# A change to a kernel

A Trainium2 kernel in raw Bass. Each change is traced through the code before it is run; then its result is given, and at the end why.

## The inputs

From the reference program:

~~~python
kernel_name = 'mk_lm_tower_d1_tok_ids512_r4_189e75'
~~~

The reference program's inputs, by name, type and shape:

~~~text
x: int32 [128, 128]
L0_tok_weight: float32 [12500, 128]
L0_tok_num_value: int32 [12500]
L0_tok_is_num: bool [12500]
L0_attn_Wq: float32 [128, 512]
L0_attn_Wkv: float32 [128, 1024]
L0_attn_scale: float32 [8]
L0_attn_mix_pre: float32 [8, 8]
L0_attn_mix_post: float32 [8, 8]
L0_attn_Wout: float32 [512, 128]
L0_attn_bout: float32 [128]
L0_ffn_Wr_sp: float32 [128, 8]
L0_ffn_br_sp: float32 [8]
L0_ffn_Wr_fq: float32 [128, 8]
L0_ffn_br_fq: float32 [8]
L0_ffn_Ws1: float32 [128, 512]
L0_ffn_bs1: float32 [512]
L0_ffn_Ws2: float32 [512, 128]
L0_ffn_bs2: float32 [128]
L0_ffn_W1_sp: float32 [8, 128, 512]
L0_ffn_b1_sp: float32 [8, 512]
L0_ffn_W2_sp: float32 [8, 512, 128]
L0_ffn_b2_sp: float32 [8, 128]
L0_ffn_W1_fq: float32 [8, 128, 512]
L0_ffn_b1_fq: float32 [8, 512]
L0_ffn_W2_fq: float32 [8, 512, 128]
L0_ffn_b2_fq: float32 [8, 128]
~~~

## The kernel

This version passes the check below. Parts that the changes do not touch are left out, as marked.

~~~python
from contextlib import ExitStack
import concourse.bass as bass
from concourse import mybir
F32 = mybir.dt.float32
F32R = mybir.dt.float32r
BF16 = mybir.dt.bfloat16
I32 = mybir.dt.int32
U8 = mybir.dt.uint8
ALU = mybir.AluOpType
ACT = mybir.ActivationFunctionType
X_AXIS = mybir.AxisListType.X
P = 128
VOCAB, D = 12500, 128
B, N = 128, 128
TILES = B * N // P
H, DH = 8, 64
HD = H * DH
HC = HD // P
# ... lines 19 to 21 left out
ROWS = E * CAP
BANKS = 2
RE = BANKS * E
EPS = 1e-5
# ... lines 26 to 30 left out
PI_BELOW = 3.1415925
HEAD = 8
ZERO_ROWS = 10
FILLS = ROWS // P // ZERO_ROWS
DROPPED = 1 << 20
# ... lines 36 to 41 stand in the diff
RING = EACH
BATCH = 8
LATE = TILES - 2 * BATCH
VR = VOCAB // P
REST = VOCAB - VR * P
VS = VR + 1
VC = 8
CHUNKS = -(-VS // VC)
def need(eng, sem, count, most=None):
    if isinstance(count, int):
        if most is not None:
            count = min(count, most)
        if count <= 0:
            return
    eng.wait_ge(sem, count)
def need_apart(eng, sem, count):
    need(eng, sem, count)
    if not isinstance(count, int):
        eng.nop(nofuse=True)
class Chain:
    def __init__(self, eng, sem):
        self.eng, self.sem, self.n, self.at = eng, sem, 0, None
    def inc(self, ins):
        self.n += 1
        ins.then_inc(self.sem, 1)
    def wait(self, apart=False):
        if self.at is None:
            self.eng.wait_ge(self.sem, self.n)
        else:
            i, first, per, before = self.at
            self.eng.wait_ge(self.sem, i * per + (self.n - first * per))
            if apart:
                self.eng.nop(nofuse=True)
    def __call__(self, ins):
        self.inc(ins)
        self.wait()
    def enter(self, i, first, per):
        self.at = (i, first, per, self.n)
    def leave(self, rounds):
        _, _, per, before = self.at
        assert self.n - before == per, (self.n - before, per)
        self.n = before + per * rounds
        self.at = None
def pipelined(eng, step, body, first, last, lead, end, chain=None, per=0):
# ... lines 86 to 100 left out
def build(nc, x, weight, num_value, is_num, Wq, Wkv, scale, mix_pre, mix_post, Wout, bout,
# ... lines 102 to 104 left out
    sent = [nc.dram_tensor(f"sent_{b}", (ROWS, WIDE), F32).ap() for b in ("sp", "fq")]
    turned = nc.dram_tensor("turned", (TILES // 4, P, 4 * P), F32).ap()
    answers = [nc.dram_tensor(f"answers_{b}", (B * N, D), F32).ap() for b in ("sp", "fq")]
    with ExitStack() as whole:
        def keep(name, shape, dt=F32):
            return whole.enter_context(nc.sbuf_tensor(name, shape, dt))
        ident = keep("ident", [P, P])
        h_sb = keep("h_sb", [P, TILES * D])
        ids = keep("ids", [P, B], I32)
        gates = keep("gates", [P, TILES * BANKS])
        x2 = keep("x2", [P, 16, WIDE])
        to_row = [keep(f"to_row{k}", [P, BATCH * BANKS], I32) for k in range(2)]
# ... lines 117 to 122 stand in the diff
        with ExitStack() as s:
            zeros = s.enter_context(nc.sbuf_tensor("zeros", [P, ZERO_ROWS, WIDE], F32))
            s_zeroed = s.enter_context(nc.semaphore("s_zeroed"))
            C = RouterConstants(lambda n, shape, dt=F32: s.enter_context(nc.sbuf_tensor(n, shape, dt)))
            mats = {n: s.enter_context(nc.sbuf_tensor(n, [P, H * D], F32R))
                    for n in ("M_hi", "M_lo", "N_hi", "N_lo")}
            masked = [s.enter_context(nc.sbuf_tensor(f"masked{k}", [P, H * N], F32)) for k in range(2)]
            off_diag = s.enter_context(nc.sbuf_tensor("off_diag", [P, N], I32))
# ... lines 131 to 142 stand in the diff
        self.power, self.var = sb("power", [P, 8]), sb("var", [P, 8])
        self.wr, self.br_b, self.bout_b = sb("wr", [P, RE]), sb("br_b", [P, RE]), sb("bout_b", [P, D])
        self.tri = sb("tri", [P, P], BF16)
        self.ones = sb("ones", [P, P], BF16)
        self.rank, self.rank_i = sb("rank", [P, E]), sb("rank_i", [P, E], I32)
        self.chosen = sb("chosen", [P, (BATCH + 1) * RE], BF16)
        self.carry = sb("carry", [P, RE])
        self.mv1 = [sb(f"mv1_{k}", [P, 4, 2]) for k in range(2)]
# ... lines 151 to 157 left out
def load_expert(sp, weights, e, slot, sem):
# ... lines 159 to 166 left out
    for dst, one in zip((slot.w1[:, :], slot.b1_c[:, :], slot.w2[:, :, :], slot.b2_b[:, :]), src):
        sp.dma_start(dst, one, allow_slow_non_contiguous=True).then_inc(sem, 16)
def split_expert(nc, dve, slot, s_hi, s_lo, count):
    nc.vector.tensor_copy(slot.w1_hi[:, :], slot.w1[:, :]).then_inc(s_hi, 1)
    dve.wait_ge(s_hi, count)
    nc.vector.tensor_tensor(slot.w1_lo[:, :], slot.w1[:, :], slot.w1_hi[:, :].bitcast(F32), ALU.subtract).then_inc(s_lo, 1)
def setup(nc, x, weight, num_value, is_num, Wq, Wkv, scale, mix_pre, mix_post, Wout,
# ... lines 174 to 180 left out
    with ExitStack() as s:
        def sb(name, shape, dt=F32):
            return s.enter_context(nc.sbuf_tensor(name, shape, dt))
        def pb(name, width):
            return s.enter_context(nc.psum_tensor(name, [P, width], F32))
        def sem(name):
            return s.enter_context(nc.semaphore(name))
# ... lines 188 to 220 left out
        S = {n: sem("s_" + n) for n in names}
# ... lines 222 to 228 left out
        def _(pool):
# ... lines 230 to 238 left out
            rows = freq_i[:, :].rearrange("q (r d) -> q r d", r=VC)
# ... lines 240 to 291 left out
        def _(sp):
# ... lines 293 to 323 left out
        def _(act):
# ... lines 325 to 335 left out
            def remix(c):
                for g in range(H):
                    ins = nc.scalar.activation(mixed[:, HC + c, g * D:(g + 1) * D], mix_src[:, HC + c, :], ACT.Copy,
# ... lines 339 to 377 left out
        def _(pe):
# ... lines 379 to 384 left out
            def angles(c):
# ... lines 386 to 389 left out
                for at in range(0, n * D, 512):
                    w = min(512, n * D - at)
                    ins = nc.tensor.matmul(ps_a[c % 2][:, at:at + w], numT[:, c * P:(c + 1) * P], freq[:, at:at + w],
                                           start=True, stop=True)
                ins.then_inc(S["angle"], 1)
            def turn(k):
# ... lines 396 to 400 left out
                for c in range(HC):
                    src = wq[:, c * P:(c + 1) * P] if k == 0 else wkv[:, (k - 1) * HD + c * P:(k - 1) * HD + (c + 1) * P]
                    ins = nc.tensor.transpose(ps_t[:, c * P:(c + 1) * P], src, ident[:, :])
# ... lines 404 to 415 left out
            def product(w, c, half):
# ... lines 417 to 424 left out
                ins = nc.tensor.matmul(dst, (wkT, wvT)[w][:, c, :], mixed[:, w * HC + c, half * 512:(half + 1) * 512],
# ... lines 426 to 428 left out
            for c in range(4):
                ins = number_rows(c)
# ... lines 431 to 433 left out
            for c in range(4, CHUNKS):
                ins = number_rows(c)
# ... lines 436 to 447 left out
        def _(dve):
# ... lines 449 to 467 left out
            for part_of, whole in ((slice(0, CHUNKS - 1), slice(0, VC)), (slice(CHUNKS - 1, CHUNKS), slice(0, last))):
                n = VC if part_of.start == 0 else last
                src = num_f[:, part_of.start * VC:part_of.start * VC + (part_of.stop - part_of.start) * n].rearrange("p (c r) -> p c r", r=n)
                nc.vector.tensor_tensor(num_hl[:, part_of, whole, 1], src, num_hl[:, part_of, whole, 0].bitcast(F32),
                                        ALU.subtract).then_inc(S["num_f"], 1)
            link.inc(nc.vector.tensor_copy(mask[:, 0:VR], isn[:, 0:VR]))
            link.inc(nc.vector.tensor_copy(mask[:, VR:VS], rest_isn[:, 0:1]))
            link.wait()
            dve.wait_ge(S["weights"], 16 * 7)
            nc.vector.tensor_copy(idx_f[:, :], idx_i[:, :]).then_inc(S["coef"], 1)
            nc.vector.tensor_scalar(mixes[:, 0, :], pre[:, :], sc[:, 0:1], None, ALU.mult).then_inc(S["coef"], 1)
            def reduce(c):
                w = rows_of(c) * D
                a, t, out = ps_a[c % 2][:, 0:w], turns[c % 2][:, 0:w], angle[c % 3][:, 0:w]
                dve.wait_ge(S["whole"], c + 1)
                link(nc.vector.scalar_tensor_tensor(a, t, -TWO_PI_HI, a, ALU.mult, ALU.add))
                nc.vector.scalar_tensor_tensor(out, t, -TWO_PI_LO, a, ALU.mult, ALU.add).then_inc(S["reduced"], 1)
# ... lines 485 to 505 left out
            for half, src in enumerate((ps_t, ps_c)):
                at = slice(half * 512, (half + 1) * 512)
                dve.wait_ge(S["hi"], 2 + half)
                link.inc(nc.vector.tensor_tensor(mats["N_lo"][:, at], src[:, :], mats["N_hi"][:, at].bitcast(F32), ALU.subtract))
            link.wait()
def send(nc, sent, x2, to_row, t, b, sem):
    c = (t % BATCH) * BANKS + b
    nc.gpsimd.indirect_dma_start(
# ... lines 514 to 520 stand in the diff
    with ExitStack() as s:
        def sb(name, shape, dt=F32):
            return s.enter_context(nc.sbuf_tensor(name, shape, dt))
        def pb(name, cols):
            return s.enter_context(nc.psum_tensor(name, [P, cols], F32))
        def sem(name):
            return s.enter_context(nc.semaphore(name))
        chosen, carry, rank, mv1, mv2, var = C.chosen, C.carry, C.rank, C.mv1, C.mv2, C.var
        got_all = sb("got", [P, 8, D])
        got = [got_all[:, k, :] for k in range(8)]
        gi = [sb(f"gi{k}", [P, 4], I32) for k in range(2)]
        x1 = [sb(f"x1_{k}", [P, 2 * D]) for k in range(2)]
        xT_hi = sb("xT_hi", [P, 4, 2 * N], F32R)
        xT_lo = sb("xT_lo", [P, 4, 2 * N], F32R)
        w_hi = [sb(f"w_hi{k}", [P, 2, H, N], F32R) for k in range(2)]
        w_lo = [sb(f"w_lo{k}", [P, 2, H, N], F32R) for k in range(2)]
# ... lines 537 to 545 left out
        rstd = [sb(f"rstd{k}", [P, 8]) for k in range(2)]
# ... lines 547 to 556 left out
        over = sb("over", [P, BATCH * BANKS])
        ps_s = pb("ps_s", H * N)
        ps_ut = pb("ps_ut", H * D)
        ps_w = [pb(f"ps_w{k}", 512) for k in range(2)]
        ps_x = pb("ps_x", 512)
# ... lines 562 to 571 stand in the diff
        s_got = [sem(f"a_got{k}") for k in range(8)]
        s_sent = [sem(f"a_sent{k}") for k in range(8)]
        s_kept = [sem(f"a_kept{k}") for k in range(2)]
        block = s.enter_context(nc.Block(no_gpsimd_drain=True))
        def live(i, k):
            return not isinstance(i, int) or 0 <= BODY * i + k < TILES
        def tile(i, k):
# ... lines 579 to 586 stand in the diff
            return i * (BODY // 4) + k // 4
        def batch(i, k):
            return i * (BODY // BATCH) + k // BATCH
        def landed(i, k):
            return (i * (BODY // 8) + k // 8 + 1) * 16
        @block.sync
        def _(sp):
            load_expert(sp, bank, 0, first, first.loaded)
            W1, b1, W2, _ = shared
            sp.dma_start(bs1_c[:, :], b1.rearrange("(c p) -> p c", p=P), allow_slow_non_contiguous=True).then_inc(S["head_w"], 16)
            for b in range(BANKS):
                z_t = sent[b].rearrange("(p n r) d -> n p (r d)", p=P, r=ZERO_ROWS)
                for n in range(FILLS):
                    sp.wait_ge(S["scored"], b * FILLS + n + 1)
                    sp.dma_start(z_t[n], zeros[:, :, :].rearrange("p r d -> p (r d)")).then_inc(s_zeroed, 16)
            def clear(n):
                a_t = answers[n // CLEARS].rearrange("(p n r) d -> n p r d", p=P, r=CLEAR_ROWS)
                sp.dma_start(a_t[n % CLEARS], zeros[:, 0:CLEAR_ROWS, 0:D]).then_inc(s_cleared, 16)
            for q in range(QUADS):
                sp.wait_ge(S["x2T"], q + 1)
                sp.dma_start(turned[q], x2T[q % 2][:, :]).then_inc(s_kept[q % 2], 16)
                clear(q)
                if q == QUADS - 3:
                    sp.wait_ge(S["x_made"], GROUPS)
                    sp.wait_ge(S["resid"], TILES)
                    sp.dma_start(ws1, W1.rearrange("p (f c) -> p f c", f=FC)).then_inc(S["head_w"], 16)
# ... lines 613 to 618 stand in the diff
            def step(i, k):
                j = k % 4
                if live(i, k - 2):
                    need(pool, S["rtot"], tile(i, k - 1))
                    need(pool, S["turned"], tile(i, k - 3))
                    nc.gpsimd.tensor_tensor(prob[k % 2][:, :].rearrange("p (g j) -> p g j", g=H),
                                            expd[k % 2][:, :].rearrange("p (g j) -> p g j", g=H),
                                            rtotal[k % 2][:, :].unsqueeze(2).to_broadcast([P, H, N]),
                                            ALU.mult).then_inc(S["normed"], 1)
                if live(i, k + 10):
                    if (k + 10) % 4 == 0:
                        q = quad(i, k + 10)
                        if (not isinstance(i, int)) or q >= 2:
                            for b in range(4):
                                pool.wait_ge(s_got[(k + 10 + b) % 8], landed(i, k + 2 + b))
                        link(nc.gpsimd.tensor_copy(gi[((k + 10) // 4) % 2][:, :], ids[:, bass.ds(tile(i, k + 10), 4)]))
                    need(pool, S["x_made"], group(i, k + 2) + 1)
                    need_apart(pool, S["resid"], tile(i, k + 3))
                    nc.gpsimd.indirect_dma_start(
# ... lines 638 to 650 stand in the diff
                    need(pool, S["x2"], group(i, k - 12), GROUPS)
                    if not isinstance(i, int):
                        pool.nop(nofuse=True)
                    m1, m2 = mv1[(k // 4 + 1) % 2], mv2[(k // 4) % 2]
                    link.inc(nc.gpsimd.tensor_scalar(var[:, 0:4], m1[:, :, 1], 1.0, EPS, ALU.mult, ALU.add))
                    link(nc.gpsimd.tensor_scalar(var[:, 4:8], m2[:, :, 1], 1.0, EPS, ALU.mult, ALU.add))
                    nc.gpsimd.tensor_tensor(rstd[(k // 4) % 2][:, :], var[:, :], C.power[:, :], ALU.pow).then_inc(S["rstd"], 1)
                if live(i, k - 20):
                    t = k - 20
                    if isinstance(i, int) and t == 0:
                        pool.wait_ge(s_zeroed, 16 * BANKS * FILLS)
# ... lines 662 to 666 left out
            for k in range(8):
                pool.wait_ge(s_sent[k], TILES // 16 * 64 - 32)
        @block.tensor
        def _(pe):
            def step(i, k):
# ... lines 672 to 674 left out
                    need(pe, S["h1"], tile(i, k - 4), TILES)
# ... lines 676 to 681 left out
                    need(pe, S["h1"], tile(i, k - 4), TILES)
# ... lines 683 to 700 left out
                if live(i, k - 3):
# ... lines 702 to 705 left out
                    mm.then_inc(S["turned"], 1)
                if k % 2 and live(i, k + 3):
# ... lines 708 to 713 left out
                    mm.then_inc(S["x_turned"], 1)
                if live(i, 2 * (k // 2 + 1)):
                    m = k // 2 + 1
                    need(pe, S["xlo"], group(i, 2 * m) + 1)
                    for q in (2 * (k % 2), 2 * (k % 2) + 1):
# ... lines 719 to 725 left out
                        mm.then_inc(S["w_made"], 1)
                if live(i, k - 4):
                    need(pe, S["turn_out"], tile(i, k - 3))
                    need(pe, S["u_out"], tile(i, k - 3))
                    need(pe, S["h1"], tile(i, k - 4))
# ... lines 731 to 737 left out
                    mm.then_inc(S["pv"], 1)
                if live(i, k - 3):
# ... lines 740 to 743 left out
                    for n, (lhs, rhs) in enumerate(((hi, "N_hi"), (hi, "N_lo"), (lo, "N_hi"))):
                        for half in range(2):
                            mm = nc.tensor.matmul(ps_ut[:, half * 512:(half + 1) * 512], lhs,
                                                  mats[rhs][:, half * 512:(half + 1) * 512], start=(n == 0), stop=(n == 2))
                    mm.then_inc(S["u_made"], 1)
                if j == 2 and live(i, k - 10):
                    need(pe, S["x2"], group(i, k - 10) + 2)
                    need(pe, S["xlo"], group(i, k + 2) + 1, GROUPS)
# ... lines 752 to 758 stand in the diff
                        need(pe, S["u_out"], TILES)
                        for b in range(2):
                            c = (n % 2) * 512 + b * P
                            mm = nc.tensor.transpose(ps_ut[:, c:c + P], x1[n % 2][:, b * D:(b + 1) * D], ident[:, :])
                        mm.then_inc(S["head_turned"], 1)
                    if 0 <= n - 1 < HEAD:
                        m = n - 1
                        pe.wait_ge(S["head_xlo"], m + 1)
                        pe.wait_ge(S["copied"], TILES)
# ... lines 768 to 774 left out
                    if 0 <= n - 2 < HEAD:
                        m = n - 2
                        pe.wait_ge(S["head_gelu"], m + 1)
                        need(pe, S["head_out"], m - 1)
                        for b in range(2):
                            for f in range(FC):
# ... lines 781 to 786 stand in the diff
            def step(i, k):
                j = k % 4
                def exps(heads):
                    for g in heads:
                        ins = nc.scalar.activation(expd[(k - 1) % 2][:, g * N:(g + 1) * N],
                                                   masked[(k - 1) % 2][:, g * N:(g + 1) * N], ACT.Exp,
# ... lines 793 to 797 left out
                    need(act, S["pv"], tile(i, k - 5))
# ... lines 799 to 810 left out
                    need(act, S["turned"], tile(i, k - 2))
                    need(act, S["pv"], tile(i, k - 4))
                    nc.scalar.activation(probT[(k - 3) % 2][:, :], ps_ut[:, :], ACT.Copy).then_inc(S["turn_out"], 1)
                if live(i, 2 * (k // 2 + 1)):
                    m = k // 2 + 1
                    for q in (2 * (k % 2), 2 * (k % 2) + 1):
                        need(act, S["w_made"], group(i, 2 * m) * 4 + q + 1)
                        need(act, S["scored"], tile(i, 2 * m) - 2)
                        nc.scalar.activation(w_hi[m % 2][:, :, 2 * q:2 * q + 2, :].rearrange("p b g j -> p g b j"),
                                             ps_w[q % 2][:, :].rearrange("p (g b j) -> p g b j", g=2, b=2),
                                             ACT.Copy).then_inc(S["w_hi"], 1)
                if k % 2 and live(i, k + 3):
                    m = group(i, k + 3)
                    need(act, S["x_turned"], m + 1)
                    need(act, S["u_made"], tile(i, k + 3) - 6)
                    nc.scalar.activation(xT_hi[:, ((k + 3) // 2) % 4, :], ps_x[:, 0:2 * N], ACT.Copy).then_inc(S["xhi"], 1)
                if live(i, k - 1):
                    exps(range(3, 8)).then_inc(S["expd"], 1)
# ... lines 829 to 835 stand in the diff
                        nc.scalar.activation(xT_hi[:, n % 4, :], ps_ut[:, (n % 2) * 512:(n % 2) * 512 + GROUP],
                                             ACT.Copy).then_inc(S["head_xhi"], 1)
                    if 0 <= n - 1 < HEAD:
                        m = n - 1
                        act.wait_ge(S["head_up"], m + 1)
                        act.wait_ge(S["normed"], TILES)
                        need(act, S["head_down"], m - 1)
                        for f in range(FC):
                            ins = nc.scalar.activation(hidden(expd[m % 2], f), hidden(ps_s, f), ACT.Gelu, bias=bs1_c[:, f:f + 1])
                        ins.then_inc(S["head_gelu"], 1)
            pipelined(act, step, BODY, FIRST, LAST, LEAD, END)
        @block.vector
        def _(dve):
            link = Chain(dve, S["chain"])
            def by_expert(t):
# ... lines 851 to 856 stand in the diff
                    need(dve, S["expd"], tile(i, k - 1))
                    need(dve, S["normed"], tile(i, k - 3))
                    nc.vector.reciprocal(rtotal[k % 2][:, :], total[(k - 2) % 4][:, :]).then_inc(S["rtot"], 1)
                if j == 0 and live(i, k - 12):
                    c = (k - 12) % BATCH * RE
                    need(dve, S["logit"], quad(i, k - 12) + 1)
                    nc.vector.tensor_tensor(logits[:, c:c + 4 * RE].rearrange("p (t e) -> p t e", t=4),
                                            ps_o[:, LOGIT_COL + c:LOGIT_COL + c + 4 * RE].rearrange("p (t e) -> p t e", t=4),
                                            C.br_b[:, :].unsqueeze(1).to_broadcast([P, 4, RE]), ALU.add).then_inc(S["logit_out"], 1)
                if k % BATCH == 2 and live(i, k - 18):
                    need(dve, S["cum"], batch(i, k - 18) + 1)
                    nc.vector.tensor_tensor(counts[:, :].rearrange("p (t e) -> p t e", e=RE),
                                            ps_o[:, CUM_COL:CUM_COL + (BATCH + 1) * RE].rearrange("p (t e) -> p t e", e=RE),
                                            carry[:, :].unsqueeze(1).to_broadcast([P, BATCH + 1, RE]), ALU.add).then_inc(S["cum_out"], 1)
# ... lines 871 to 883 left out
                if live(i, 2 * (k // 2 + 1)):
                    m = k // 2 + 1
                    for q in (2 * (k % 2), 2 * (k % 2) + 1):
                        need(dve, S["w_hi"], group(i, 2 * m) * 4 + q + 1)
                        dst, hi = (w[m % 2][:, :, 2 * q:2 * q + 2, :].rearrange("p b g j -> p g b j") for w in (w_lo, w_hi))
                        nc.vector.tensor_tensor(dst, ps_w[q % 2][:, :].rearrange("p (g b j) -> p g b j", g=2, b=2),
                                                hi.bitcast(F32), ALU.subtract).then_inc(S["w_lo"], 1)
                next(route, None)
                if j in (1, 2) and live(i, k - 8 - (j == 1)):
                    t0 = k - 8 - (j == 1)
                    if j == 1:
                        need(dve, S["rstd"], quad(i, k) + 2)
                    need(dve, s_sent[t0 // 2 % 8], i * 64 + t0 // 16 * 64)
                    for b in range(2):
                        t = t0 + b
                        a = ((t // 4) % 2, t % 4)
                        mean, rs = mv2[a[0]][:, a[1], 0:1], rstd[a[0]][:, 4 + a[1]:5 + a[1]]
                        ins = nc.vector.tensor_scalar(x2[:, t % 16, 0:D], h_sb[:, bass.ds(tile(i, t) * D, D)], mean, rs,
                                                      ALU.subtract, ALU.mult)
                    ins.then_inc(S["x2"], 1)
                    if j == 2:
                        q0 = (k - 10) % 16
                        link.inc(nc.vector.tensor_copy(x2[:, q0:q0 + 4, D], C.token[:, bass.ds(tile(i, k - 10), 4)]))
                        n2 = norm2[:, bass.ds(tile(i, k - 10) * 2, 8)].rearrange("p (t c) -> p t c", c=2)
# ... lines 908 to 923 stand in the diff
                if live(i, k - 4):
                    hk = h_sb[:, bass.ds(tile(i, k - 4) * D, D)]
                    need(dve, S["pv"], tile(i, k - 3))
                    need(dve, S["resid"], tile(i, k - 3))
                    nc.vector.tensor_tensor(hk, ps_o[:, 0:D], hk, ALU.add).then_inc(S["h1"], 1)
# ... lines 929 to 938 stand in the diff
                if k % 2 and live(i, k + 3):
                    need(dve, S["xhi"], group(i, k + 3) + 1)
                    c = ((k + 3) // 2) % 4
                    nc.vector.tensor_tensor(xT_lo[:, c, :], ps_x[:, 0:2 * N], xT_hi[:, c, :].bitcast(F32), ALU.subtract).then_inc(S["xlo"], 1)
                if live(i, k - 4):
                    link.wait(apart=True)
                    ins = nc.vector.bn_aggr(mv2[((k - 4) // 4) % 2][:, k % 4, :], stat[4 + j][:, :])
                    if j == 3:
                        ins.then_inc(S["stat2"], 1)
# ... lines 948 to 951 left out
                def head_norm(n):
                    need(dve, S["head_turned"], n - 1)
                    for b in range(2):
                        t = 2 * n + b
                        ins = nc.vector.tensor_scalar(x1[n % 2][:, b * D:(b + 1) * D], h_sb[:, t * D:(t + 1) * D],
                                                      norm2[:, 2 * t:2 * t + 1], norm2[:, 2 * t + 1:2 * t + 2],
                                                      ALU.subtract, ALU.mult)
                    ins.then_inc(S["head_made"], 1)
# ... lines 960 to 966 stand in the diff
                        nc.vector.tensor_copy(ws1_hi, ws1).then_inc(S["head_hi"], 1)
                        head_norm(0)
                        dve.wait_ge(S["head_hi"], 1)
                        link.inc(nc.vector.tensor_tensor(ws1_lo, ws1, ws1_hi.bitcast(F32), ALU.subtract))
                    if n + 1 < HEAD:
                        head_norm(n + 1)
                    if n < HEAD:
                        dve.wait_ge(S["head_xhi"], n + 1)
                        nc.vector.tensor_tensor(xT_lo[:, n % 4, :], ps_ut[:, (n % 2) * 512:(n % 2) * 512 + GROUP],
                                                xT_hi[:, n % 4, :].bitcast(F32), ALU.subtract).then_inc(S["head_xlo"], 1)
                    if 0 <= n - 2 < HEAD:
# ... lines 978 to 980 left out
                        nc.vector.tensor_tensor(h, ps_w[m % 2][:, 0:GROUP], h, ALU.add).then_inc(S["head_out"], 1)
            def router(i, k):
                at = k % BATCH
                if not live(i, k - 16 - at):
                    return
                if at == 0:
# ... lines 987 to 989 left out
                    link.wait()
                    link.inc(nc.vector.tensor_tensor(by_expert(work2), by_expert(logits), over_experts(top), ALU.is_equal))
                    nc.vector.tensor_tensor(by_expert(work), by_expert(logits), over_experts(top), ALU.subtract).then_inc(S["gate_in"], 1)
                    yield
                    link.wait()
                    link.inc(nc.vector.tensor_tensor(by_expert(work2), by_expert(work2),
                                                     rank[:, :].unsqueeze(1).to_broadcast([P, BATCH * BANKS, E]), ALU.mult))
                if at == 1:
                    link.wait()
                    link.inc(nc.vector.tensor_reduce(key[:, :], by_expert(work2), X_AXIS, ALU.max))
                    yield
                    link.wait()
                    nc.vector.tensor_tensor(by_expert(chosen)[:, 0:BATCH * BANKS, :], rank[:, :].unsqueeze(1).to_broadcast([P, BATCH * BANKS, E]),
                                            over_experts(key), ALU.is_equal).then_inc(S["chosen"], 1)
                if at == 2:
# ... lines 1005 to 1008 left out
                    link.wait()
# ... lines 1010 to 1014 left out
                if at == 3:
                    link.wait()
# ... lines 1017 to 1019 left out
                    link.wait()
                    link.inc(nc.vector.scalar_tensor_tensor(slot[:, :], place[:, :], float(CAP), key[:, :], ALU.min, ALU.add))
                    c = tile(i, k - 19) * BANKS
                    link.inc(nc.vector.scalar_tensor_tensor(gates[:, bass.ds(c, BATCH * BANKS)], place[:, :], CAP + 0.5, gate[:, :],
                                                            ALU.is_lt, ALU.mult))
                    yield
                    link.wait()
# ... lines 1027 to 1033 stand in the diff
    BODY = 2 * EACH
    PAIRS = ALL // BODY
# ... lines 1036 to 1049 stand in the diff
        ps_x = [s.enter_context(nc.psum_tensor(f"ex_ps_x{k}", [P, 512], F32)) for k in range(2)]
        ps_h = [s.enter_context(nc.psum_tensor(f"ex_ps_h{k}", [P, FC, G], F32)) for k in range(2)]
        ps_o = [s.enter_context(nc.psum_tensor(f"ex_ps_o{k}", [P, 512], F32)) for k in range(2)]
        S = {n: sem(n) for n in ("turned", "xhi", "xlo", "up", "gelu", "down", "out", "late")}
# ... lines 1054 to 1060 stand in the diff
        def group(i, k):
            return i * BODY + k
        def expert(i, k):
            return i * 2 + k // EACH
        def side(k):
# ... lines 1066 to 1078 left out
        def _(sp):
            bs2 = banks[BANKS][3]
            sp.dma_start(bs2_b[:, :], bs2.rearrange("(o d) -> o d", o=1).to_broadcast([P, D])).then_inc(s_bs2, 16)
            def step(i, k, bank):
                a = k + 4
                if opening(i, a):
                    need(sp, S["w_lo"], expert(i, a) - 1)
                    need_apart(sp, S["down"], group(i, a) - EACH)
# ... lines 1087 to 1093 stand in the diff
                        sp.wait_ge(S["late"], 16 * LATES)
                    src = sent[b][bass.ds((group(i, a) - b * GROUPS) * G, G), :]
                    sp.dma_start(rows[a % RING][:, :, :], src.rearrange("(s p) d -> p s d", p=P)).then_inc(s_in[a % RING], 16)
            looped(sp, step)
            for a in range(BACK):
                at = slice(a % 2 * G, (a % 2 + 1) * G)
                sp.dma_start(xT[a][:, :], turned[(HEAD + a) // 2, :, at]).then_inc(s_x[a], 16)
        @block.tensor
        def _(pe):
            def step(i, k, bank):
                if live(i, k + 1):
                    c, r = (k + 1) % 2, (k + 1) % RING
                    pe.wait_ge(s_in[r], (ring(i, k + 1) + 1) * 16)
# ... lines 1107 to 1109 left out
                    mm.then_inc(S["turned"], 1)
# ... lines 1111 to 1132 left out
        def _(act):
            def step(i, k, bank):
                if live(i, k + 1):
# ... lines 1136 to 1138 left out
                    nc.scalar.activation(xT_hi[c][:, :], ps_x[c][:, 0:G], ACT.Copy).then_inc(S["xhi"], 1)
                if live(i, k):
# ... lines 1141 to 1143 left out
                    for f in range(FC):
                        ins = nc.scalar.activation(hid[c][:, f, :], ps_h[c][:, f, :], ACT.Gelu, bias=slot[side(k)].b1_c[:, f:f + 1])
# ... lines 1146 to 1148 left out
        def _(dve):
# ... lines 1150 to 1160 left out
                    nc.vector.tensor_tensor(xT_lo[c][:, :], ps_x[c][:, 0:G], xT_hi[c][:, :].bitcast(F32), ALU.subtract).then_inc(S["xlo"], 1)
# ... lines 1162 to 1173 left out
        def _(pool):
# ... lines 1175 to 1186 left out
def shared_ffn(nc, first, answers, turned, h_sb, gates, xT, s_x, res, s_scattered, out):
    G = GROUP
    GROUPS = B * N // G - HEAD
    BODY, FIRST, LAST = 4, GROUPS // 4, GROUPS // 4
    ALL = BANKS * EACH * E
    with ExitStack() as s:
        def sb(n, shape, dt=F32):
            return s.enter_context(nc.sbuf_tensor(f"sh_{n}", shape, dt))
        def sem(n):
            return s.enter_context(nc.semaphore(f"sh_{n}"))
# ... lines 1197 to 1203 left out
        ps_h = [s.enter_context(nc.psum_tensor(f"sh_ps_h{k}", [P, FC, G], F32)) for k in range(2)]
        ps_o = [s.enter_context(nc.psum_tensor(f"sh_ps_o{k}", [P, 512], F32)) for k in range(2)]
        S = {n: sem(n) for n in ("xhi", "xlo", "up", "gelu", "down", "half", "part", "out",
                                 "one_back", "one_part", "one_out", "one_put")}
# ... lines 1208 to 1210 left out
        def live(i, k):
            return not isinstance(i, int) or 0 <= BODY * i + k < GROUPS
        def group(i, k):
            return i * BODY + k
        def tile(i, k, b):
            return (group(i, k) + HEAD) * 2 + b
# ... lines 1217 to 1225 left out
        def _(sp):
            def load_x(i, a):
                need(sp, S["xlo"], group(i, a) - BACK + 1)
                q = (i * BODY + HEAD + a) // 2 if isinstance(i, int) else i * (BODY // 2) + (HEAD + a) // 2
                at = slice(a % 2 * G, (a % 2 + 1) * G)
# ... lines 1231 to 1260 left out
        def _(pe):
# ... lines 1262 to 1284 left out
        def _(act):
            def step(i, k):
# ... lines 1287 to 1291 left out
                if live(i, k):
# ... lines 1293 to 1295 left out
                    for f in range(FC):
                        ins = nc.scalar.activation(hid[c][:, f, :], ps_h[c][:, f, :], ACT.Gelu, bias=first.b1_c[:, f:f + 1])
# ... lines 1298 to 1300 left out
        def _(dve):
            def step(i, k):
# ... lines 1303 to 1305 left out
                    nc.vector.tensor_tensor(xT_lo[c][:, :], xT[(k + 1) % BACK][:, :], xT_hi[c][:, :].bitcast(F32), ALU.subtract).then_inc(S["xlo"], 1)
                if live(i, k - 1):
# ... lines 1308 to 1310 left out
                    for b in range(2):
                        t = tile(i, k - 1, b)
                        ins = nc.vector.scalar_tensor_tensor(part[c][:, b, :], back[0][r][:, b, :], gates[:, bass.ds(t * 2, 1)],
# ... lines 1314 to 1316 left out
                    for b in range(2):
                        t = tile(i, k - 1, b)
                        ins = nc.vector.scalar_tensor_tensor(part[c][:, b, :], back[1][r][:, b, :], gates[:, bass.ds(t * 2 + 1, 1)],
# ... lines 1320 to 1356 left out
~~~

## The check

Each version is built for the chip and then run in the instruction-level simulator with its race detector on. The run must end, and the outputs must be finite and agree with the reference within bounds. A version can fail by a data race, a semaphore race, a deadlock, NaN or inf, wrong values, a read of memory that it has not written, or a refusal by the build. The simulator fills memory that was never written with NaN and refuses most reads of bytes that still belong to an earlier tile.

## Change 1, to the kernel above

~~~diff
--- before.py
+++ after.py
@@ -36,6 +36,8 @@
 WIDE = D + 4
 CLEAR_ROWS = 8
 BACK = 4
+AHEAD = 2
+WARM = 24
 CLEARS = B * N // P // CLEAR_ROWS
 GROUP = 2 * P
 EACH = CAP // GROUP
@@ -117,6 +119,8 @@
         norm2 = keep("norm2", [P, TILES * 2])
         s_scattered = [whole.enter_context(nc.semaphore(f"scattered{k}")) for k in range(RING)]
         s_cleared = whole.enter_context(nc.semaphore("s_cleared"))
+        rows = [keep(f"rows{k}", [P, 2, WIDE]) for k in range(RING)]
+        s_in = [whole.enter_context(nc.semaphore(f"rows_in{k}")) for k in range(RING)]
         banks = ((W1_sp, b1_sp, W2_sp, b2_sp), (W1_fq, b1_fq, W2_fq, b2_fq), (Ws1, bs1, Ws2, bs2))
         first = ExpertSlot(keep, 0)
         first.loaded, first.s_hi, first.s_lo = (whole.enter_context(nc.semaphore(n)) for n in ("w_loaded", "w_hi", "w_lo"))
@@ -131,12 +135,12 @@
             setup(nc, x, weight, num_value, is_num, Wq, Wkv, scale, mix_pre, mix_post, Wout,
                   bout, Wr_sp, br_sp, Wr_fq, br_fq, table, sent, ident, ids, mats, masked, off_diag, h_sb, zeros, C, x2)
             attention(nc, banks[0], banks[2], first, C, table, sent, ident, h_sb, ids,
-                      gates, norm2, x2, to_row, mats, masked, off_diag, zeros, s_zeroed, answers, s_cleared, turned)
+                      gates, norm2, x2, to_row, mats, masked, off_diag, zeros, s_zeroed, answers, s_cleared, turned, rows, s_in)
         res = [keep(f"res{k}", [P, 2, D]) for k in range(RING)]
         tokens = [keep(f"tokens{k}", [P, 2], I32) for k in range(RING)]
         xT = [keep(f"xT{k}", [P, GROUP]) for k in range(BACK)]
         s_x = [whole.enter_context(nc.semaphore(f"xT_in{k}")) for k in range(BACK)]
-        experts(nc, banks, first, sent, x2, to_row, answers, ident, h_sb, res, tokens, turned, xT, s_x, s_scattered, s_cleared)
+        experts(nc, banks, first, sent, x2, to_row, answers, ident, h_sb, res, tokens, rows, s_in, turned, xT, s_x, s_scattered, s_cleared)
         shared_ffn(nc, first, answers, turned, h_sb, gates, xT, s_x, res, s_scattered, out.rearrange("b n d -> (b n) d"))
 class RouterConstants:
     def __init__(self, sb):
@@ -514,7 +518,7 @@
         sent[b], bass.IndirectOffsetOnAxis(ap=to_row[(t // BATCH) % 2][:, c:c + 1], axis=0),
         x2[:, t % 16, :], None, bounds_check=ROWS - 1, oob_is_err=False).then_inc(sem, 16)
 def attention(nc, bank, shared, first, C, table, sent, ident, h_sb, ids, gates, norm2,
-              x2, to_row, mats, masked, off_diag, zeros, s_zeroed, answers, s_cleared, turned):
+              x2, to_row, mats, masked, off_diag, zeros, s_zeroed, answers, s_cleared, turned, rows, s_in):
     BODY, FIRST, LAST, LEAD, END = 16, 8, 8, 12, TILES + 20
     GROUPS, QUADS = TILES // 2, TILES // 4
     LOGIT_COL, CUM_COL = D, D + BATCH * RE
@@ -562,10 +566,11 @@
         ps_o = pb("ps_o", 512)
         ws1, ws2, bs1_c = got_all[:, 0:FC, :], got_all[:, FC:2 * FC, :], sb("bs1_c", [P, FC])
         ws1_hi, ws1_lo = w_hi[0][:, 0, 0:FC, :], w_lo[0][:, 0, 0:FC, :]
-        AFTER = {132: (0,), 133: (1,), 134: (2,), 135: (3,), 136: (4,), 139: range(5, HEAD + 2)}
+        AFTER = {132: (0,), 133: (1,), 135: (2,), 136: (3,), 138: (4,), 139: range(5, HEAD + 2)}
+        BEHIND = {132: (0,), 133: (1,), 135: (2,), 137: (3,), 139: range(4, HEAD + 2)}
         names = ("head_w", "head_hi", "head_made", "head_turned", "head_xhi", "head_xlo", "head_up", "head_gelu",
                  "head_down", "head_out", "scored", "copied", "maxed", "expd", "rtot", "normed", "turned", "turn_out", "u_made", "u_out",
-                 "pv", "h1", "w_made", "w_hi", "w_lo", "x_made", "x_turned", "xhi", "xlo", "stat1", "stat2",
+                 "pv", "h1", "w_made", "w_hi", "w_lo", "x_made", "x_turned", "xhi", "xlo", "first_stat", "first_rstd", "stat1", "stat2",
                  "rstd", "x2", "x2_turned", "x2T", "logit", "logit_out", "chosen", "cum", "cum_out", "routed",
                  "gate_in", "gate_exp", "resid", "chain", "pchain")
         S = {n: sem("a_" + n) for n in names}
@@ -579,8 +584,8 @@
             return i * BODY + k
         def group(i, k):
             return i * (BODY // 2) + k // 2
-        def head_stages(i, k):
-            return AFTER.get(k, ()) if isinstance(i, int) else ()
+        def head_stages(k, at=None):
+            return (AFTER if at is None else at).get(k, ())
         def hidden(t, f):
             return t[:, f * GROUP:(f + 1) * GROUP]
         def quad(i, k):
@@ -613,6 +618,10 @@
                     sp.dma_start(ws2, W2.rearrange("(c p) d -> p c d", p=P)).then_inc(S["head_w"], 16)
             for k in range(2):
                 sp.wait_ge(s_kept[k], 16 * QUADS // 2)
+            for k in range(8):
+                sp.wait_ge(s_sent[k], TILES // 16 * 64 - 32)
+            for a in range(AHEAD):
+                sp.dma_start(rows[a][:, :, :], sent[0][a * GROUP:(a + 1) * GROUP, :].rearrange("(s p) d -> p s d", p=P)).then_inc(s_in[a], 16)
         @block.gpsimd
         def _(pool):
             link = Chain(pool, S["pchain"])
@@ -638,13 +647,19 @@
                         got[(k + 10) % 8][:, :], None, table,
                         bass.IndirectOffsetOnAxis(ap=gi[((k + 10) // 4) % 2][:, (k + 10) % 4:(k + 10) % 4 + 1], axis=0),
                     ).then_inc(s_got[(k + 10) % 8], 16)
-                if live(i, k + 7):
-                    pool.wait_ge(s_got[(k + 7) % 8], landed(i, k + 7))
-                    nc.gpsimd.tensor_tensor(h_sb[:, bass.ds(tile(i, k + 7) * D, D)], got[(k + 7) % 8][:, :],
+                for t in range(5) if k == -3 else (k + 7,) if k > -3 and live(i, k + 7) else ():
+                    pool.wait_ge(s_got[t % 8], landed(i, t))
+                    nc.gpsimd.tensor_tensor(h_sb[:, t * D:(t + 1) * D], got[t % 8][:, :],
                                             C.bout_b[:, :], ALU.add).then_inc(S["resid"], 1)
-                if j == 0 and (live(i, k + 4) or live(i, k - 8)):
+                if k in (-6, -5):
+                    c = slice(2 * k + 12, 2 * k + 14)
+                    need(pool, S["first_stat"], k + 7)
+                    link.wait()
+                    link(nc.gpsimd.tensor_scalar(var[:, c], mv1[0][:, c, 1], 1.0, EPS, ALU.mult, ALU.add))
+                    nc.gpsimd.tensor_tensor(rstd[1][:, c], var[:, c], C.power[:, c], ALU.pow).then_inc(S["first_rstd"], 1)
+                if j == 0 and k >= 0 and (live(i, k + 4) or live(i, k - 8)):
                     if live(i, k + 4):
-                        need(pool, S["stat1"], quad(i, k + 4) + 1)
+                        need(pool, S["stat1"], quad(i, k) + 1)
                     if live(i, k - 8):
                         need(pool, S["stat2"], quad(i, k - 8) + 1)
                     need(pool, S["x_made"], group(i, k), GROUPS)
@@ -752,7 +767,7 @@
                     for b in range(4):
                         mm = nc.tensor.transpose(ps_x[:, b * N:(b + 1) * N], x2[:, (k - 10 + b) % 16, 0:D], ident[:, :])
                     mm.then_inc(S["x2_turned"], 1)
-                for n in head_stages(i, k):
+                for n in head_stages(k):
                     if n < HEAD:
                         pe.wait_ge(S["head_made"], n + 1)
                         need(pe, S["head_xlo"], n - 1)
@@ -781,6 +796,8 @@
                                 mm = nc.tensor.matmul(ps_w[m % 2][:, b * D:(b + 1) * D], hidden(expd[m % 2], f)[:, b * P:(b + 1) * P],
                                                       ws2[:, f, :], start=(f == 0), stop=(f == FC - 1))
                         mm.then_inc(S["head_down"], 1)
+            for _ in range(WARM):
+                nc.tensor.matmul(ps_o[:, 0:D], ident[:, :], ident[:, :], start=True, stop=True)
             pipelined(pe, step, BODY, FIRST, LAST, LEAD, END)
         @block.scalar
         def _(act):
@@ -829,7 +846,7 @@
                 if k % BATCH == 1 and live(i, k - 17):
                     need(act, S["gate_in"], batch(i, k - 17) + 1)
                     nc.scalar.activation(expo[:, :], work[:, :], ACT.Exp).then_inc(S["gate_exp"], 1)
-                for n in head_stages(i, k):
+                for n in head_stages(k, BEHIND):
                     if n < HEAD:
                         act.wait_ge(S["head_turned"], n + 1)
                         need(act, S["head_up"], n - 3)
@@ -851,6 +868,14 @@
                 return t[:, :].rearrange("p (n e) -> p n e", e=E)
             def over_experts(t):
                 return t[:, :].unsqueeze(2).to_broadcast([P, BATCH * BANKS, E])
+            def normalize(t0):
+                need(dve, S["x_turned"], t0 // 2 - 1)
+                for b in range(2):
+                    t = t0 + b
+                    mean, rs = mv1[(t // 4) % 2][:, t % 4, 0:1], rstd[(t // 4 - 1) % 2][:, t % 4:t % 4 + 1]
+                    ins = nc.vector.tensor_scalar(x1[(t0 // 2) % 2][:, b * D:(b + 1) * D], got[t % 8][:, :], mean, rs,
+                                                  ALU.subtract, ALU.mult)
+                ins.then_inc(S["x_made"], 1)
             def step(i, k):
                 j = k % 4
                 if live(i, k - 2):
@@ -908,16 +933,9 @@
                         a = ((k - 10) // 4) % 2
                         link.inc(nc.vector.tensor_copy(n2[:, :, 0], mv2[a][:, :, 0]))
                         link.inc(nc.vector.tensor_copy(n2[:, :, 1], rstd[a][:, 4:8]))
-                if k % 2 == 0 and live(i, k + 4):
-                    need(dve, S["rstd"], quad(i, k) + 2)
-                    need(dve, S["x_turned"], group(i, k + 2))
-                    for b in range(2):
-                        t = k + 4 + b
-                        a = ((t // 4) % 2, t % 4)
-                        mean, rs = mv1[a[0]][:, a[1], 0:1], rstd[(t // 4 - 1) % 2][:, a[1]:a[1] + 1]
-                        ins = nc.vector.tensor_scalar(x1[((k + 4) // 2) % 2][:, b * D:(b + 1) * D], got[t % 8][:, :], mean, rs,
-                                                      ALU.subtract, ALU.mult)
-                    ins.then_inc(S["x_made"], 1)
+                if k % 2 == 0 and k >= 0 and live(i, k + 4):
+                    need(dve, S["rstd"], quad(i, k) + 1)
+                    normalize(k + 4)
                 if live(i, k + 8):
                     dve.wait_ge(s_got[k % 8], landed(i, k + 8))
                     link.inc(nc.vector.bn_stats(stat[j][:, :], got[k % 8][:, :]))
@@ -929,10 +947,15 @@
                 if live(i, k + 8):
                     link.wait(apart=True)
                     ins = nc.vector.bn_aggr(mv1[((k + 8) // 4) % 2][:, k % 4, :], stat[j][:, :])
-                    if j == 3:
+                    if k in (-7, -5):
+                        ins.then_inc(S["first_stat"], 1)
+                    elif j == 3:
                         ins.then_inc(S["stat1"], 1)
                     else:
                         link.inc(ins)
+                    if k in (-6, -4):
+                        need(dve, S["first_rstd"], k // 2 + 4)
+                        normalize(k + 6)
                 if live(i, k - 4):
                     need_apart(dve, S["h1"], tile(i, k - 3))
                     link.inc(nc.vector.bn_stats(stat[4 + j][:, :], hk))
@@ -960,7 +983,7 @@
                 if isinstance(i, int) and k == TILES:
                     dve.wait_ge(first.loaded, 64)
                     split_expert(nc, dve, first, first.s_hi, first.s_lo, 1)
-                for n in head_stages(i, k):
+                for n in head_stages(k, BEHIND):
                     if n == 0:
                         dve.wait_ge(S["scored"], TILES)
                         dve.wait_ge(S["head_w"], 48)
@@ -1027,7 +1050,7 @@
                     nc.vector.tensor_tensor(to_row[((k - 19) // BATCH) % 2][:, :], slot[:, :], over[:, :], ALU.add).then_inc(S["routed"], 1)
             pipelined(dve, step, BODY, FIRST, LAST, LEAD, END, link, VCHAIN)
             link.wait()
-def experts(nc, banks, first, sent, x2, to_row, answers, ident, h_sb, res, tokens, turned, xT, s_x, s_scattered, s_cleared):
+def experts(nc, banks, first, sent, x2, to_row, answers, ident, h_sb, res, tokens, rows, s_in, turned, xT, s_x, s_scattered, s_cleared):
     G = GROUP
     GROUPS = EACH * E
     ALL = BANKS * GROUPS
@@ -1036,14 +1059,13 @@
     LOOPS = ((1, E // 2 - 1), (E // 2 + 1, PAIRS - 1))
     LOADS = 64
     LATES = TILES - LATE
-    LATE_AT = (*range(BODY), *range(3 * BODY, 3 * BODY + LATES - BODY))
+    LATE_AT = tuple(range(1, 1 + 2 * LATES, 2))
     with ExitStack() as s:
         def sb(n, shape, dt=F32):
             return s.enter_context(nc.sbuf_tensor(f"ex_{n}", shape, dt))
         def sem(n):
             return s.enter_context(nc.semaphore(f"ex_{n}"))
         slot = [first, ExpertSlot(sb, 1)]
-        rows = [sb(f"rows{k}", [P, 2, WIDE]) for k in range(RING)]
         xT_hi = [sb(f"xT_hi{k}", [P, G], F32R) for k in range(2)]
         xT_lo = [sb(f"xT_lo{k}", [P, G], F32R) for k in range(2)]
         hid = [sb(f"hid{k}", [P, FC, G]) for k in range(2)]
@@ -1054,7 +1076,6 @@
         S["w_hi"], S["w_lo"] = first.s_hi, first.s_lo
         bs2_b, s_bs2 = sb("bs2_b", [P, D]), sem("bs2")
         s_w = [first.loaded, sem("loaded")]
-        s_in = [sem(f"in{k}") for k in range(RING)]
         block = s.enter_context(nc.Block(no_gpsimd_drain=True))
         def live(i, k):
             return not isinstance(i, int) or 0 <= BODY * i + k < ALL
@@ -1087,7 +1108,7 @@
                     need_apart(sp, S["out"], group(i, a) - EACH)
                     b = bank_of(i, a, bank)
                     load_expert(sp, banks[b], expert(i, a) - b * E, slot[side(a)], s_w[side(a)])
-                if live(i, a):
+                if live(i, a) and a >= AHEAD:
                     b = bank_of(i, a, bank)
                     need(sp, S["xlo"], group(i, a) - RING + 1)
                     if isinstance(i, int) and group(i, a) == GROUPS:
~~~

### Trace

1. Inventory of the diff, in order.
- Constants: `AHEAD = 2` and `WARM = 24`.
- `rows` and `s_in` move to `keep`/`whole`, so they are live through setup and attention; the signatures of `attention` and `experts` follow.
- `AFTER` is retimed and `BEHIND` is added; `head_stages` loses its `i` argument.
- Semaphores `first_stat` and `first_rstd` are added.
- SP: after the `s_kept` waits, it waits on the eight `s_sent` and loads `rows[0..1]` from `sent[0]`.
- Pool: `resid` for tiles 0..4 is gathered at k = -3. Tiles 0..3 get their rstd at k = -6 and -5. The quad block now needs `k >= 0`, and its stat1 threshold goes from `quad(i, k + 4) + 1` to `quad(i, k) + 1`.
- PE: warm-up matmuls into `ps_o`.
- DVE: `normalize` is added; the wait before it goes from `quad(i, k) + 2` to `+ 1`; tiles 1 and 3 signal `first_stat`; tiles 0..3 are normalised at k = -6 and -4.
- Experts: `LATE_AT` is changed, and row loads with a < 2 are dropped.

2. `rows` prefetch: are all bank 0 sends finished? The eight waits are for `TILES // 16 * 64 - 32` = 480 each. Each semaphore serves two tiles of every 16, with two banks: 64 per 16 tiles, 512 in full. Two bank 1 sends per semaphore (32) fall among the late tiles, leaving 480. Pool already waits for the same value at its end. The Trainium skill's DMA page says data has landed only when the full increment has arrived, and 480 is that full total. The zero fills precede through Pool's `s_zeroed` wait. The order holds.

3. First consumer: PE waits `s_in[r]` for `(ring + 1) * 16`. Entries 0 and 1 receive their 16 in attention, and the experts load is skipped for exactly a = 0 and 1. For a >= 2 nothing changes, so the counts agree. The SBUF total for attention cannot be formed, because allocations are left out.

4. Warm-up: `ps_o[:, 0:D]` with `ident` for both operands is 128 fp32 columns in one bank, fp32 SBUF operands, output in PSUM. PE writes there before its own pipeline. DVE reads `ps_o` only after `pv`, `logit` or `cum`, all later PE signals. PE completes matmuls in order, so this is clean.

5. Opening rstd: DVE at k = -8 aggregates tile 0 (chain), and at k = -7 tile 1 with `first_stat` = 1. The `link.wait(apart=True)` before the second aggregation covers the first. Pool at k = -6 waits for k + 7 = 1, takes c = 0:2, writes `rstd[1][:, 0:2]` and signals `first_rstd` = 1. DVE at k = -6 waits for -3 + 4 = 1 and calls `normalize(0)`, which reads `rstd[(0 - 1) % 2]` = `rstd[1]`. The second pair: DVE k = -5 gives 2, Pool k = -5 uses 2:4, DVE k = -4 waits for 2 and normalises tiles 2 and 3. Names and slots match.

6. stat1 counting: tile 3 at k = -5 now takes the `first_stat` branch, so stat1 reaches 1 at k = -1 (tile 7), 2 at k = 3, 3 at k = 7 and 4 at k = 11. Pool at k = 0 needs `quad(0) + 1` = 1, at k = 4 needs 2, at k = 8 needs 3, at k = 12 needs 4. These thresholds are right.

7. rstd counting: the quad block used to run at k = -4 as well. Before the change the count was 1 at -4, 2 at 0, 3 at 4, 4 at 8. With `j == 0 and k >= 0` it is 1 at 0, 2 at 4, 3 at 8, 4 at 12. Who waits on `S["rstd"]`? The normalising wait was lowered to `quad(i, k) + 1`: k = 0 needs 1, k = 4 needs 2, k = 8 needs 3, all met. `first_rstd` does not increment `rstd`.

8. Was every other waiter lowered too? The x2 block on DVE, printed in the kernel and untouched by any hunk, reads:
`if j in (1, 2) and live(i, k - 8 - (j == 1)):` and `if j == 1: need(dve, S["rstd"], quad(i, k) + 2)`.
Its first run is k = 9, where k - 9 = 0 is live. It requires 9 // 4 + 2 = 4. The old count after Pool's k = 8 was 4. The new count after Pool's k = 8 is 3, so DVE needs Pool's k = 12 increment.

9. Can Pool reach that increment while DVE stands at k = 9? At k = 12, `live(i, 16)` is true, so `need(pool, S["stat1"], quad(i, k) + 1)` asks for stat1 >= 4. Step 6 puts the fourth stat1 on tile 19's `bn_aggr`, at DVE k = 11. In step k = 9 the x2 wait stands in front of that on the same in-order DVE stream. DVE at 9 waits for Pool at 12, which waits for DVE at 11. No other printed line increments `rstd` or `stat1`. The omitted Pool lines 662 to 666 are not seen to increment either.

10. Is the attention pipeline really run with these absolute k values? `FIRST, LAST = 8, 8` with BODY 16 spans all 128 tiles, and `AFTER` is keyed by 132 and up with `i` an int, so k is absolute with i = 0. Even for another split, the first trip through k = 9 has the same numbers.

11. Head stages: PE stage 3 at 136 needs `head_made` 4, from DVE stage 2 at 135, and `head_gelu` 2, from ACT stage 2 at 135. PE stage 4 at 138 needs ACT and DVE stage 3 at 137, which need `head_turned` 4 from PE at 136. No cycle there.

12. `LATE_AT` is now 1, 3, ..., 31. `LOOPS` holds a range that begins at 1, and the old tuple left a gap after the first pair. Positions inside a loop might never be issued, which would starve `sp.wait_ge(S["late"], 16 * LATES)`. The lines that use the tuple are left out, so this stays a secondary suspicion, and it also comes later in time.

13. Weighing: the rstd threshold in the x2 block is off by one against the new count, and the cycle of steps 8 and 9 does not depend on the schedule. It occurs near the ninth tile, before any output exists. The possible `LATE_AT` starvation would be the same kind of failure, later. The forecast is a hang in attention, with DVE at k = 9 waiting for rstd 4 and Pool at k = 12 waiting for stat1 4.

Verdict before the run: it deadlocks (chance of passing: 4 in 100).

### Result

The version deadlocked.

~~~text
DeadlockException: Deadlock detected!
simulate(): machine quiescent with 8 timeline(s) still parked — deadlock:
  Core 0: DVE waits for PL, PL waits for DVE.
  Core 0: DVE is stuck at I-14539 (TensorScalarPtr, kernel.py:926): a_rstd (Sem175) is 3 and must be >= 4. PL I-1011 (TensorTensor, kernel.py:672) would add 1, but comes 24 instructions after I-970, where PL is stuck; 30 more instructions would add to it.
  Core 0: PL is stuck at I-970 (EventSemaphore, just before kernel.py:633): a_rtot (Sem156) is 8 and must be >= 9. DVE I-14556 (Reciprocal, kernel.py:884) would add 1, but comes 10 instructions after I-14539, where DVE is stuck; 119 more instructions would add to it.
  Core 0: SP is stuck at I-656 (DMACopy, kernel.py:606): a_scored (Sem152) is 11 and must be >= 12. PE I-3911 (Matmult, kernel.py:713) would add 1, but comes 39 instructions after I-3866, where PE is stuck; 116 more instructions would add to it.
  Core 0: ACT is stuck at I-11273 (EventSemaphore, just before kernel.py:836): a_w_made (Sem164) is 24 and must be >= 25. PE I-3872 (Matmult, kernel.py:740) would add 1, but comes 6 instructions after I-3866, where PE is stuck; 231 more instructions would add to it.
  Core 0: PE is stuck at I-3866 (EventSemaphore, just before kernel.py:738): a_xlo (Sem170) is 6 and must be >= 7. DVE I-14551 (TensorTensor, kernel.py:965) would add 1, but comes 7 instructions after I-14539, where DVE is stuck; 57 more instructions would add to it.
~~~

## Trying a fix

Step 8 found this: DVE's `a_rstd` is 3 where the x2 line's `quad(i, k) + 2` asks for 4. Pool, however, parks earlier than step 9 says, on `a_rtot` 9, needed at k = 10. The threshold must fall by one, as in the normalising wait.

~~~diff
--- before.py
+++ after.py
@@ -918,5 +918,5 @@
                     t0 = k - 8 - (j == 1)
                     if j == 1:
-                        need(dve, S["rstd"], quad(i, k) + 2)
+                        need(dve, S["rstd"], quad(i, k) + 1)
                     need(dve, s_sent[t0 // 2 % 8], i * 64 + t0 // 16 * 64)
                     for b in range(2):
~~~

Pool's block at k = 8 makes the count 3, exactly the values that x2 reads at k = 9; at k = 133 the wait is 34, reached at Pool's k = 132. The order of the data is as before the change. The remaining risk is a later fault that this stop hid, chiefly `LATE_AT`, whose odd positions may fall inside left-out loops and starve the `late` wait. Chance of passing: 72 in 100.

The patched version passed the check.

The pass confirms that the x2 threshold caused the stall and that a `LATE_AT` starvation, a guess at left-out lines, did not occur; the patched version was not run on a chip. It cures the fault and gives up nothing of the change. "The threshold must fall by one" is too strong: counting one opening pow in `rstd` and raising the normalising wait to `+ 2` would, by the counts, also restore the numbering (not run).

## Why change 1 failed

The deciding rule comes from the code: a wait cannot be met if the increment it lacks depends on work behind that wait in its own stream. Before the change, Pool's extra `rstd` increment at k = -4 let its k = 8 block bring the count to the x2 line's `+ 2`. Pool's k = 8 block fills `rstd[0][:, 4:8]` for tiles 0 to 3, so the lower threshold still covers the data. The same semaphore cycle would hang a chip (not run).

The trace in hindsight. The real cause was reached, and step 8 decided it. The recounts in steps 6 and 7 hold.

Steps 9 and 13 are false about where Pool stops. Step 13 says "Pool at k = 12 waiting for stat1 4", but Pool never gets to that wait. The stat1 wait would close a cycle as well, but a later one.

Step 12 rested on left-out lines; the patched version keeps the same `LATE_AT`, and the check met no starvation from it. The same pass shows no fault in the `rows` prefetch, the warm-up or the head stages. Step 10 leaned on the left-out body of `pipelined`.

To carry over. When a change drops, adds or moves an increment of a semaphore, list every wait on that semaphore, including those in lines the diff does not touch, and recompute each threshold. To name the stall point, walk the other engine's waits in order from there and stop at the first one that cannot be met.
